# Graph attention, adjacency convolutions and normalisation on a 6250-node graph

A Trainium2 kernel in raw Bass, and a series of changes to it. Each change is traced through the code, then its result is given.

The kernel is written with explicit semaphores: one SBUF arena of 53000 fp32 columns per partition, eight PSUM banks, and one program per engine. SP loads edge windows and stores results, Pool gathers table rows for each edge by indirect DMA, DVE builds one-hot rows, segment scans and normalisations, PE does the matmuls, and ACT evacuates banks and applies `Exp`, `Tanh` and `Sqrt`. Most phases run 25 rounds of five groups in `Fori` loops, with two to five buffer slots per stage. Semaphores count loads, uses, stores and evacuations, and the engines wait for thresholds computed from the round, group or turn, and the layer. Windows with more than 384 edges are finished by separate overflow loops.

## The inputs

The reference program's inputs, by name, type and shape:

~~~text
x: float32 [6250, 64]
src: int32 [200000]
dst: int32 [200000]
edge_attr_32: float32 [200000, 32]
edge_weight: float32 [200000]
L0_gnn_W1: float32 [64, 256]
L0_gnn_al1: float32 [4, 64]
L0_gnn_ar1: float32 [4, 64]
L0_gnn_b1: float32 [4, 64]
L0_gnn_W2: float32 [64, 256]
L0_gnn_al2: float32 [4, 64]
L0_gnn_ar2: float32 [4, 64]
L0_gnn_b2: float32 [4, 64]
L1_gnn_W0: float32 [64, 64]
L1_gnn_b0: float32 [64]
L1_gnn_W1: float32 [64, 64]
L1_gnn_b1: float32 [64]
L1_gnn_W2: float32 [64, 64]
L1_gnn_b2: float32 [64]
L1_gnn_Wf: float32 [256, 64]
L1_gnn_bf: float32 [64]
L3_gnn_W1: float32 [64, 64]
L3_gnn_b1: float32 [64]
L3_gnn_We1: float32 [32, 64]
L3_gnn_be1: float32 [64]
L3_gnn_bias1: float32 [64]
L3_gnn_W2: float32 [64, 64]
L3_gnn_b2: float32 [64]
L3_gnn_We2: float32 [32, 64]
L3_gnn_be2: float32 [64]
L3_gnn_bias2: float32 [64]
L3_gnn_g1: float32 [64]
L3_gnn_beta1: float32 [64]
L3_gnn_g2: float32 [64]
L3_gnn_beta2: float32 [64]
~~~

## The kernel

This version passes the check below. Parts that the changes do not touch are left out, as marked.

~~~python
import numpy as np
import concourse.bass as bass
from concourse import mybir
from contextlib import ExitStack
F32 = mybir.dt.float32
I32 = mybir.dt.int32
F16 = mybir.dt.float16
BF16 = mybir.dt.bfloat16
ALU = mybir.AluOpType
ACT = mybir.ActivationFunctionType
AX = mybir.AxisListType
N = 6250
E = 200000
F = 64
H = 4
ED = 32
P = 128
EC = 1568
EP = P * EC
GB = 16
NB = EC // GB
WN = 10
WG = 5
NG = 5
GN = WN * WG
BN = GN * NG
NT = BN // 2
T = N // NT
B = N // BN
NW = N // WN
NGR = N // GN
CH = 3
CAP = CH * P
KEY = 512
REC = 6
REC2 = 2 * H + 1
XC = F + 1 + H
EF = ED + 2
AGG = F + 1
QC = 1 + 2 * F
NQ = 5
QT = T // NQ
BIG = 1.0e30
RND = 12582912.0
LN_EPS = 1e-05
BN_EPS = 1e-05
def build(nc, a):
    ctx = ExitStack()
    with ctx:
        def dram(name, shape, dt=F32):
            return nc.dram_tensor(name, shape, dt, kind="Internal").ap()
        def sem(name):
            return ctx.enter_context(nc.semaphore(name))
# ... lines 54 to 64 left out
        SB = 53000
        arena = ctx.enter_context(nc.sbuf_tensor("arena", [P, SB], F32))
        top = [0]
        def at(off, parts, *dims):
            n = int(np.prod(dims))
            assert off + n <= SB, (off, n)
            v = arena[0:parts, off:off + n]
            if len(dims) == 1:
                return v
            names = "abcde"[:len(dims)]
            return v.rearrange(f"p ({' '.join(names)}) -> p {' '.join(names)}",
                               **{names[i]: dims[i] for i in range(1, len(dims))})
        def new(parts, *dims):
            off = top[0]
            top[0] += (int(np.prod(dims)) + 7) // 8 * 8
            return at(off, parts, *dims)
# ... lines 81 to 152 left out
        dst_i = new(P, EC).bitcast(I32)
        dst_f = new(P, EC)
        pen = new(P, EC + 1)
        scan_b = new(P, EC)
        edge_dst = new(P, 2).bitcast(I32)
        edge_f = new(P, 2)
        pens = new(P, 5)
        ends = new(P, 6, H)
        rows_t = new(H, 4, P)
        chain = new(H, 2, P)
        carry = new(H, 2, P)
        carry_e = new(P, 2, H)
        penf = new(P, 2, EC)
        assert top[0] <= SB, top[0]
        top[0] = sc_top
        RC = EC // 8
# ... lines 169 to 212 left out
        bank = [ctx.enter_context(nc.psum_tensor(f"bank{i}", [P, 512], F32)) for i in range(8)]
        def bc(ap, axis, n):
            v = ap.unsqueeze(axis)
            shape = list(v.shape)
            shape[axis] = n
            return v.to_broadcast(shape)
        S = {}
        def s(name):
            if name not in S:
                S[name] = sem(name)
            return S[name]
        for names in (
            "consts_made pool_const edges_loaded heads_loaded weights_loaded x_loaded rec_made rec_stored "
            "ptr_rows_wanted ptr_rows_here ptr_made ptr_out ptr_back items_made items_out items_back xT_loaded "
            "v_made wgat_cleared wgat_loaded el_psum table_made table_stored er_stored idx_copied el_copied "
            "onehot_made adj_psum adj_evacuated seg_evacuated ov_loaded ov_onehot ov_psum ov_added "
            "ov_stored scan_loaded ends_made ends_t chain_in chain_made chain_t carry_back rec2_made "
            "logits_made exp_made rhs_made win_psum win_evac ga_loaded ga_logits ga_exp ga_rhs ga_psum ga_added "
            "ga_stored gw_loaded gat_psum gat_y gat_tanh gat_h gat_hT gat_hTc gat_v gat_xt "
            "gat_done gat_sum conv_w we_made pn_copied pn_psum pn_evac out_stored ln_var ln_std "
            "passed_sp passed_pool cv_input cv_self cv_agg cv_aggc cv_y cv_ev cv_yT cv_yTc cv_f cv_done bn_sum bn_mean bn_var bn_std "
        ).split():
            s(names)
        gathered = [sem(f"gathered{i}") for i in range(2)]
        rec2_stored = [sem(f"rec2_stored{i}") for i in range(2)]
        rows_stored = [sem(f"rows_stored{i}") for i in range(2)]
        adj_loaded = [sem(f"adj_loaded{i}") for i in range(NG)]
        adj_used = [sem(f"adj_used{i}") for i in range(NG)]
        adj_stored = [sem(f"adj_stored{i}") for i in range(3)]
        win_loaded = [sem(f"win_loaded{i}") for i in range(NG)]
        win_used = [sem(f"win_used{i}") for i in range(NG)]
# ... lines 244 to 249 left out
        def edge_rows(dram_ap, off):
            return dram_ap[bass.ds(off, CAP), :].rearrange("(p c) f -> p (c f)", c=CH)
        def nodes(dram_ap):
            return dram_ap.rearrange("(t p) f -> p t f", p=NT)
        def flat(ap):
            k = len(ap.shape) - 1
            if k == 1:
                return ap
            names = "abcde"[:k]
            return ap.rearrange(f"p {' '.join(names)} -> p ({' '.join(names)})")
        def wait_reg(eng, semaphore, value):
            eng.wait_ge(semaphore, value)
            eng.sem_inc(s(f"passed_{'sp' if eng is nc.sync else 'pool'}"), 1)
        def prep_sync(sp):
            sp.dma_start(src_idx, a["src"]).then_inc(s("edges_loaded"), 16)
            sp.dma_start(tmp[0].bitcast(I32), a["dst"].rearrange("a b -> (a b)").rearrange("(p c) -> p c", p=P)).then_inc(s("edges_loaded"), 16)
            sp.dma_start(tmp[1], a["edge_weight"]).then_inc(s("edges_loaded"), 16)
            sp.dma_start(x_sb, nodes(a["x"])).then_inc(s("x_loaded"), 16)
            sp.wait_ge(s("rec_made"), 1)
            sp.dma_start(rec_d.rearrange("(p c) f -> p (c f)", p=P), flat(rec_all)).then_inc(s("rec_stored"), 16)
            sp.wait_ge(s("rec_stored"), 16)
            sp.dma_start(heads.bitcast(I32), a["dst_heads"].partition_broadcast(NT) if False else a["dst_heads"].to_broadcast([NT, EC])).then_inc(s("heads_loaded"), 16)
            sp.dma_start(xT_sb, a["xT"]).then_inc(s("xT_loaded"), 16)
            sp.wait_ge(s("ptr_made"), 1)
            with nc.allow_non_contiguous_dma(reason="625 window starts"):
                sp.dma_start(ptr_d[0, 0:NW].rearrange("(c p) -> p c", p=NT), ptr_f).then_inc(s("ptr_out"), 16)
                sp.dma_start(ptri_d[0, 0:NW].rearrange("(c p) -> p c", p=NT), ptr_i).then_inc(s("ptr_out"), 16)
            sp.dma_start(ptr_d[:, NW:NW + 1], ptr_end).then_inc(s("ptr_out"), 16)
            sp.wait_ge(s("ptr_out"), 48)
            sp.dma_start(ptrb, ptr_d.to_broadcast([NT, NW + 1])).then_inc(s("ptr_back"), 16)
            sp.dma_start(ptr_row[:, 0:NW], ptri_d[:, 0:NW]).then_inc(s("ptr_back"), 16)
            sp.wait_ge(s("items_made"), 1)
            with nc.allow_non_contiguous_dma(reason="the overflow items"):
                for i in range(4):
                    sp.dma_start(items_d[i, :].rearrange("(c p) -> p c", p=NT), iti[:, i, :]).then_inc(s("items_out"), 16)
            sp.wait_ge(s("items_out"), 64)
            sp.dma_start(items, items_d.rearrange("i k -> (i k)").unsqueeze(0)).then_inc(s("items_back"), 16)
            sp.wait_ge(s("items_back"), 16)
        def logit_weights_sync(sp):
            for l in range(2):
                sp.dma_start(wv[:, l, :], a[f"L0_gnn_W{l + 1}"]).then_inc(s("weights_loaded"), 16)
                for i, n in enumerate(("al", "ar")):
                    sp.dma_start(alr[:, 2 * l + i, :], a[f"L0_gnn_{n}{l + 1}"].rearrange("h f -> (h f)").unsqueeze(0).to_broadcast([F, H * F])).then_inc(s("weights_loaded"), 16)
        def gat_weights_sync(sp, layer):
            if layer:
                sp.wait_ge(s("gat_done"), 1)
            else:
                sp.wait_ge(s("wgat_cleared"), 1)
            sp.dma_start(wgat[0:F, :, 0:F], a[f"L0_gnn_W{layer + 1}"].rearrange("k (h f) -> k h f", h=H)).then_inc(s("wgat_loaded"), 16)
            sp.dma_start(gbias, a[f"L0_gnn_b{layer + 1}"].rearrange("h f -> (h f)").unsqueeze(0).to_broadcast([NT, H * F])).then_inc(s("wgat_loaded"), 16)
        def table_sync(sp, layer):
            sp.wait_ge(s("table_made"), layer + 1)
            sp.dma_start(nodes(table_d), xt).then_inc(s("table_stored"), 16)
            sp.dma_start(nodes(er_d), er_sb).then_inc(s("er_stored"), 16)
        def adj_sync(sp):
            with sp.Fori(0, B) as b:
                for g in range(NG):
                    wait_reg(sp, adj_used[g], b * 2)
                    for w in range(WG):
                        off = sp.value_load(ptr_row[0:1, bass.ds(b * (NG * WG) + g * WG + w, 1)], min_val=0, max_val=EP - CAP)
                        sp.dma_start(rec_sl[:, g, w, :], edge_rows(rec_d, off)).then_inc(adj_loaded[g], 16)
                        sp.dma_start(ef_sl[:, g, w, :], edge_rows(a["edge_features"], off)).then_inc(adj_loaded[g], 16)
        def adj_window(d, group, node):
            return d[bass.ds(group, 1), :, :, bass.ds(node, WN)].rearrange("a p t n -> p (a t) n")
        def item(eng, row, k, top_):
            return eng.value_load(items[0:1, bass.ds(k + row * NW, 1)], min_val=0, max_val=top_)
        def adj_overflow_sync(sp):
# ... lines 317 to 319 left out
            with sp.If(count > 0):
                with sp.Fori(0, count) as k:
# ... lines 322 to 329 left out
                    for i, d in enumerate((adj_w_d, adj_c_d)):
                        sp.dma_start(adj_window(d, group, node), ov_adj[:, i, :].rearrange("p (t n) -> p t n", n=WN)).then_inc(s("ov_stored"), 16)
                    sp.wait_ge(s("ov_stored"), k * 32 + 32)
        def scan_sync(sp, layer):
            sp.wait_ge(s("win_evac"), layer * NGR)
            if layer == 0:
                for i, n in enumerate((2, 2, 1)):
                    sp.wait_ge(adj_stored[i], 32 * B * n)
                sp.wait_ge(s("seg_evacuated"), NGR)
            else:
                sp.wait_ge(s("gat_done"), 1)
            sp.dma_start(dst_i, a["dst"].rearrange("a b -> (a b)").rearrange("(p c) -> p c", p=P)).then_inc(s("scan_loaded"), 16)
            dflat = a["dst"].rearrange("a b -> (a b)")
            with nc.allow_non_contiguous_dma(reason="one neighbour per partition"):
                sp.dma_start(edge_dst[1:P, 0:1], dflat[EC - 1:EP - 1].rearrange("(p c) -> p c", c=EC)[:, 0:1]).then_inc(s("scan_loaded"), 16) if False else \
                    sp.dma_start(edge_dst[1:P, 0:1], dflat[EC - 1:EC - 1 + (P - 1) * EC].rearrange("(p c) -> p c", c=EC)[:, 0:1]).then_inc(s("scan_loaded"), 16)
                sp.dma_start(edge_dst[0:P - 1, 1:2], dflat[EC:EP].rearrange("(p c) -> p c", c=EC)[:, 0:1]).then_inc(s("scan_loaded"), 16)
                sp.dma_start(edge_dst[0:1, 0:1], dflat[EP - 1:EP].unsqueeze(0)).then_inc(s("scan_loaded"), 16)
                sp.dma_start(edge_dst[P - 1:P, 1:2], dflat[0:1].unsqueeze(0)).then_inc(s("scan_loaded"), 16)
            for c in range(8):
                sp.wait_ge(s("rec2_made"), layer * 8 + c + 1)
                sp.dma_start(rec2_d.rearrange("(p c) f -> p (c f)", p=P)[:, c * RC * REC2:(c + 1) * RC * REC2],
                             flat(rec2_c[:, c % 2])).then_inc(rec2_stored[c % 2], 16)
        def win_sync(sp, layer):
            for i in range(2):
                sp.wait_ge(rec2_stored[i], 16 * 4 * (layer + 1))
            sp.wait_ge(s("er_stored"), 16 * (layer + 1))
            for i in range(2):
                sp.wait_ge(rows_stored[i], 16 * (NB // 2) * (layer + 1))
            with sp.Fori(0, B) as b:
                for g in range(NG):
                    wait_reg(sp, win_used[g], b * 2 + layer * 2 * B)
                    for w in range(WG):
                        off = sp.value_load(ptr_row[0:1, bass.ds(b * (NG * WG) + g * WG + w, 1)], min_val=0, max_val=EP - CAP)
                        sp.dma_start(rec2_sl[:, g, w, :], edge_rows(rec2_d, off)).then_inc(win_loaded[g], 16)
                        sp.dma_start(rows_sl[:, g, w, :], edge_rows(rows_d, off)).then_inc(win_loaded[g], 16)
                    sp.dma_start(er_sl[:, g, :], er_d[bass.ds(b * BN + g * GN, GN), :].rearrange("n h -> (n h)").unsqueeze(0).to_broadcast([P, GN * H])).then_inc(win_loaded[g], 16)
            for g in range(NG):
                sp.wait_ge(win_stored[g], 16 * B * (layer + 1))
        def agg_window(node):
            return agg_d[:, :, bass.ds(node, WN)]
        def win_overflow_sync(sp, layer):
            count = sp.value_load(n_items, min_val=0, max_val=NW)
            with sp.If(count > 0):
                with sp.Fori(0, count) as k:
# ... lines 375 to 378 left out
                    sp.dma_start(rows_sl[:, 0, 0, :], edge_rows(rows_d, off)).then_inc(s("ga_loaded"), 16)
                    sp.dma_start(er_sl[:, 0, 0:WN * H], er_d[bass.ds(node, WN), :].rearrange("n h -> (n h)").unsqueeze(0).to_broadcast([P, WN * H])).then_inc(s("ga_loaded"), 16)
                    sp.dma_start(ov_agg.rearrange("p (h n) -> p h n", h=H), agg_window(node)).then_inc(s("ga_loaded"), 16)
                    sp.wait_ge(s("ga_added"), ga_base(sp, layer) + k + 1)
                    sp.dma_start(agg_window(node), ov_agg.rearrange("p (h n) -> p h n", h=H)).then_inc(s("ga_stored"), 16)
                    sp.wait_ge(s("ga_stored"), (ga_base(sp, layer) + k) * 16 + 16)
        def ga_base(eng, layer):
            return eng.value_load(n_items, min_val=0, max_val=NW) if layer else 0
        def gat_sync(sp, layer):
            with sp.Fori(0, B // NG) as i:
                for u in range(NG):
                    sp.wait_ge(agg_used[u], i + layer * (B // NG))
                    sp.dma_start(agg_sl[:, u], agg_d[:, :, bass.ds(i * (NG * BN) + u * BN, BN)]).then_inc(agg_loaded[u], 16)
        def conv_weights_sync(sp):
# ... lines 393 to 399 left out
            for i, n in enumerate(("L1_gnn_b0", "L1_gnn_b1", "L1_gnn_b2", "L1_gnn_bf", "L3_gnn_b1", "L3_gnn_b2", "L3_gnn_bias1", "L3_gnn_bias2",
                                   "L3_gnn_g1", "L3_gnn_beta1", "L3_gnn_g2", "L3_gnn_beta2")):
                sp.dma_start(bconv[:, i, :], a[n].unsqueeze(0).to_broadcast([NT, F])).then_inc(q, 16)
            for i in range(2):
                sp.dma_start(we[0:ED, 1 + i * F:1 + (i + 1) * F], a[f"L3_gnn_We{i + 1}"]).then_inc(q, 16)
                sp.dma_start(bsum[ED:ED + 1, 0, i * F:(i + 1) * F], a[f"L3_gnn_b{i + 1}"].unsqueeze(0)).then_inc(q, 16)
                sp.dma_start(bsum[ED:ED + 1, 1, i * F:(i + 1) * F], a[f"L3_gnn_be{i + 1}"].unsqueeze(0)).then_inc(q, 16)
        CONV_W = 16 * (5 + 1 + 12 + 6)
        def conv_sync(sp, n, adj):
            with sp.Fori(0, B) as b:
                for q in range(NQ):
                    sp.wait_ge(cv_used[q], b + n * B)
                    sp.dma_start(adj_sl[:, q], adj[bass.ds(b * NG, NG), :, q * QT:(q + 1) * QT, :].rearrange("g p t n -> p g (t n)")).then_inc(cv_loaded[q], 16)
        @block.sync
        def _(sp):
# ... lines 415 to 431 left out
            for n, adj in enumerate((adj_w_d, adj_w_d, adj_w_d, adj_c_d, adj_c_d, adj_c_d)):
                if n == 0:
                    sp.wait_ge(s("pn_evac"), 1)
                conv_sync(sp, n, adj)
            sp.wait_ge(s("cv_done"), 7)
            sp.dma_start(nodes(a["out"]), x_sb).then_inc(s("out_stored"), 16)
            sp.wait_ge(s("out_stored"), 16)
        def consts_pool(pool):
            g = nc.gpsimd
            g.iota(iota_wn, [[1, WN]], base=0, channel_multiplier=0, allow_small_or_imprecise_dtypes=True)
# ... lines 442 to 445 left out
            g.memset(ones, 1.0)
            g.memset(ident, 0.0).then_inc(s("pool_const"), 1)
            g.memset(flip, 0.0).then_inc(s("pool_const"), 1)
            pool.wait_ge(s("pool_const"), 2)
            g.affine_select(out=ident, in_=ident, compare_op=ALU.not_equal, fill=1.0, base=0, pattern=[[-1, P]], channel_multiplier=1).then_inc(s("consts_made"), 1)
            g.affine_select(out=flip, in_=flip, compare_op=ALU.not_equal, fill=1.0, base=1 - P, pattern=[[1, P]], channel_multiplier=1).then_inc(s("consts_made"), 1)
            pool.wait_ge(s("rec_stored"), 16)
            g.iota(thr, [[WN * NT, 5]], base=0, channel_multiplier=WN, allow_small_or_imprecise_dtypes=True)
            g.iota(kid, [[NT, 5]], base=0, channel_multiplier=1, allow_small_or_imprecise_dtypes=True)
            g.iota(iota_nw, [[1, NW]], base=0, channel_multiplier=0, allow_small_or_imprecise_dtypes=True)
            g.memset(onesw, 1.0).then_inc(s("consts_made"), 1)
            pool.wait_ge(s("ptr_rows_wanted"), 1)
            for c in range(5):
                g.indirect_dma_start(rowd[:, c, :], None, a["dst"], bass.IndirectOffsetOnAxis(ap=rowi[:, c:c + 1], axis=0)).then_inc(s("ptr_rows_here"), 16)
        def gather_pool(pool, layer):
            g = nc.gpsimd
            base = layer * (NB // 2)
            def issue(slot, turn, batch):
                pool.wait_ge(rows_stored[slot], turn * 16)
                g.tensor_copy(gidx[:, slot, :], src_idx[:, bass.ds(batch * GB, GB)] if not isinstance(batch, int) else src_idx[:, batch * GB:(batch + 1) * GB]).then_inc(s("idx_copied"), 1)
                wait_reg(pool, s("idx_copied"), turn * 2 + slot + 1)
                for j in range(GB):
                    g.indirect_dma_start(gbuf[:, slot, j, :], None, table_d, bass.IndirectOffsetOnAxis(ap=gidx[:, slot, j:j + 1], axis=0)).then_inc(gathered[slot], 16)
            def finish(slot, turn, batch):
                pool.wait_ge(gathered[slot], turn * (16 * GB) + 16 * GB)
                cols = bass.ds(batch * GB, GB) if not isinstance(batch, int) else slice(batch * GB, (batch + 1) * GB)
                g.tensor_copy(el_e[:, :, cols], gbuf[:, slot, :, F + 1:XC].rearrange("p c h -> p h c")).then_inc(s("el_copied"), 1)
                dcols = bass.ds(batch * (GB * XC), GB * XC) if not isinstance(batch, int) else slice(batch * GB * XC, (batch + 1) * GB * XC)
                pool.wait_ge(s("el_copied"), turn * 2 + slot + 1)
                g.dma_start(rows_d.rearrange("(p c) f -> p (c f)", p=P)[:, dcols], flat(gbuf[:, slot])).then_inc(rows_stored[slot], 16)
            pool.wait_ge(s("table_stored"), 16 * (layer + 1))
            issue(0, base, 0)
            with pool.Fori(0, NB // 2 - 1) as i:
                issue(1, i + base, i * 2 + 1)
                finish(0, i + base, i * 2)
                issue(0, i + (base + 1), i * 2 + 2)
                finish(1, i + base, i * 2 + 1)
# ... lines 483 to 486 left out
        @block.gpsimd
        def _(pool):
            consts_pool(pool)
            pool.wait_ge(s("rec_made"), 1)
            gather_pool(pool, 0)
            pool.wait_ge(s("rec2_made"), 8)
            gather_pool(pool, 1)
        v = nc.vector
# ... lines 495 to 596 left out
        def table0_vector(d):
            d.wait_ge(s("x_loaded"), 16)
            v.tensor_copy(xt[:, :, 0:F], x_sb)
            v.memset(xt[:, :, F:F + 1], 1.0)
            d.wait_ge(s("el_psum"), 1)
            e = bank[7][0:NT, 0:T * 2 * H].rearrange("p (t k) -> p t k", k=2 * H)
            v.tensor_copy(xt[:, :, F + 1:XC], e[:, :, 0:H])
            v.tensor_copy(er_sb, e[:, :, H:2 * H])
            d.drain().then_inc(s("table_made"), 1)
        def one_hots(d, slot, rec, key, c):
            v.tensor_scalar(col_oh[:, slot, c, :], iota_key, key, None, ALU.is_equal)
            v.tensor_scalar(row_oh[:, slot, c, 3, :], iota_lo, rec[:, c * REC + 1:c * REC + 2], None, ALU.is_equal)
            for i in range(3):
                v.tensor_scalar(row_oh[:, slot, c, i, :], iota_lo, rec[:, c * REC + 1:c * REC + 2], rec[:, c * REC + 2 + i:c * REC + 3 + i], ALU.is_equal, ALU.mult)
        def keys(d, par, recs, wk, wn, nw):
            r = recs.rearrange("p w (c r) -> p w c r", r=REC)
            n = nw * CH
            v.tensor_tensor(ckey[:, par, 0:n].rearrange("p (w c) -> p w c", c=CH), r[:, :, :, 0], bc(wk, 2, CH), ALU.subtract)
            v.tensor_tensor(cdl[:, par, 0:n].rearrange("p (w c) -> p w c", c=CH), r[:, :, :, 5], bc(wn, 2, CH), ALU.subtract)
            d.drain()
            v.tensor_tensor(coh[:, par, 0:n, :], bc(cdl[:, par, 0:n], 2, WN), bc(iota_wn, 1, n), ALU.is_equal)
# ... lines 618 to 649 left out
        def scan_vector(d, layer):
            d.wait_ge(s("scan_loaded"), 80 * (layer + 1))
            v.tensor_copy(dst_f, dst_i)
            v.tensor_copy(edge_f, edge_dst)
# ... lines 654 to 675 left out
            v.tensor_copy(ends[:, 1, :], mx_e[:, :, 0])
            v.tensor_tensor(pens[:, 3:4], pens[:, 0:1], pens[:, 2:3], ALU.add)
            d.drain()
            v.tensor_copy(ends[:, 2, :], pens[:, 3:4].to_broadcast([P, H]))
            v.tensor_copy(ends[:, 4, :], pens[:, 0:1].to_broadcast([P, H]))
            v.tensor_copy(ends[:, 5, :], pens[:, 1:2].to_broadcast([P, H]))
            v.tensor_tensor(pens[:, 4:5], pens[:, 1:2], pens[:, 2:3], ALU.add)
            d.drain()
            v.tensor_copy(ends[:, 3, :], pens[:, 4:5].to_broadcast([P, H]))
            d.drain().then_inc(s("ends_made"), 1)
            d.wait_ge(s("ends_t"), layer + 1)
            v.tensor_copy(flat(rows_t), bank[6][0:H, 0:4 * P])
            d.drain()
            for i in range(2):
                v.tensor_tensor_scan(chain[:, i, :], rows_t[:, 2 + i, :], rows_t[:, i, :], -BIG, ALU.add, ALU.max)
# ... lines 691 to 694 left out
            v.tensor_copy(carry[:, 1, 0:P - 1], chain[:, 1, 0:P - 1][:, ::-1])
            d.drain().then_inc(s("chain_made"), 1)
            d.wait_ge(s("chain_t"), layer + 1)
            for i in range(2):
                v.tensor_tensor(carry_e[:, i, :], ends[:, 4 + i, :], bank[7][:, i * H:(i + 1) * H], ALU.add)
            d.drain()
            for h in range(H):
                for i in range(2):
                    v.scalar_tensor_tensor(mx_e[:, h, :], penf[:, i], carry_e[:, i, h:h + 1], mx_e[:, h, :], ALU.add, ALU.max)
                    d.drain()
            for c in range(8):
                if c >= 2:
                    d.wait_ge(rec2_stored[c % 2], 16 * (4 * layer + c // 2))
                cols = slice(c * RC, (c + 1) * RC)
                o = rec2_c[:, c % 2]
                if c == 0:
                    v.tensor_copy(scan_b, dst_f)
                    d.drain()
                v.tensor_copy(o[:, :, 0:H], el_e[:, :, cols].rearrange("p h c -> p c h"))
                v.tensor_copy(o[:, :, H:2 * H], mx_e[:, :, cols].rearrange("p h c -> p c h"))
                v.tensor_copy(o[:, :, 2 * H], scan_b[:, cols])
                d.drain().then_inc(s("rec2_made"), 1)
        def logits(d, par, recs, er, wn, nw):
            n = nw * CH
# ... lines 719 to 738 left out
        def weighted(par, n):
            v.tensor_tensor(grh[:, par, 0:n, :].rearrange("p n (h j) -> p n h j", h=H), bc(goh[:, par, 0:n, :], 2, H),
                            bc(gex[:, par, 0:n * H].rearrange("p (n h) -> p n h", h=H), 3, WN), ALU.mult)
        def win_vector(d, layer):
            ng = NG * B * layer
            def weigh(par, count):
                d.wait_ge(s("exp_made"), count)
                weighted(par, CH * WG)
                d.drain().then_inc(s("rhs_made"), 1)
# ... lines 748 to 920 left out
        def _(d):
# ... lines 922 to 940 left out
            v.tensor_tensor(xin, x_sb, bc(dinv, 2, F), ALU.mult)
            d.drain().then_inc(s("cv_done"), 1)
            conv_vector(d, 0, xin, hout)
            d.drain().then_inc(s("cv_done"), 1)
            conv_vector(d, 1, hout, xin)
            d.drain().then_inc(s("cv_done"), 1)
            conv_vector(d, 2, xin, None)
            v.tensor_tensor(x_sb, x_sb, facc, ALU.add)
# ... lines 949 to 951 left out
            layer_norm(d)
            d.drain().then_inc(s("cv_done"), 1)
            conv_vector(d, 3, x_sb, hout)
            v.tensor_copy(x_sb, hout)
            d.drain()
            layer_norm(d)
            d.drain().then_inc(s("cv_done"), 1)
            conv_vector(d, 4, x_sb, hout)
            batch_norm(d, hout, 0)
            d.drain().then_inc(s("cv_done"), 1)
            conv_vector(d, 5, hout, xin)
            batch_norm(d, xin, 1)
            v.tensor_tensor(x_sb, x_sb, xin, ALU.add)
            d.drain()
            layer_norm(d)
            d.drain().then_inc(s("cv_done"), 1)
        mm = nc.tensor.matmul
        def prep_tensor(pe):
            pe.wait_ge(s("xT_loaded"), 16)
            pe.wait_ge(s("v_made"), 1)
            for t in range(T):
                last = mm(bank[7][0:NT, t * 2 * H:(t + 1) * 2 * H], lhsT=xT_sb[:, t * NT:(t + 1) * NT], rhs=vw[:, 0, :], start=True, stop=True)
            last.then_inc(s("el_psum"), 1)
        def adj_window_mms(slot, g, w, wb, cb, seg, oh, seg_done=None):
            for c in range(CH):
                last = mm(seg, lhsT=ef_sl[:, g, w, c * EF:(c + 1) * EF], rhs=oh[:, c, :], start=(c == 0), stop=(c == CH - 1))
            if seg_done is not None:
                last.then_inc(seg_done, 1)
            for c in range(CH):
                for i in range(3):
                    mm(wb, lhsT=row_oh[:, slot, c, i, :], rhs=col_oh[:, slot, c, :], start=(c == 0 and i == 0), stop=(c == CH - 1 and i == 2))
            for c in range(CH):
                last = mm(cb, lhsT=row_oh[:, slot, c, 3, :], rhs=col_oh[:, slot, c, :], start=(c == 0), stop=(c == CH - 1))
            return last
        def adj_tensor(pe):
            with pe.Fori(0, B) as b:
                for g in range(NG):
                    pe.wait_ge(adj_loaded[g], b * (32 * WG) + 32 * WG)
                    pe.wait_ge(s("seg_evacuated"), b * NG + max(0, g - 1))
                    for w in range(WG):
                        n = g * WG + w
                        pe.wait_ge(s("adj_evacuated"), b * (NG * WG) + max(0, n - 1))
                        pe.wait_ge(s("onehot_made"), b * (NG * WG) + (n + 1))
                        pair = 2 * (n % 2)
                        last = adj_window_mms(n % 2, g, w, bank[pair][:, 0:T * WN], bank[pair + 1][:, 0:T * WN],
                                              bank[4 + g % 2][0:EF, w * WN:(w + 1) * WN], coh[:, g % 2, w * CH:(w + 1) * CH, :],
                                              adj_used[g] if w == WG - 1 else None)
                        last.then_inc(s("adj_psum"), 1)
        def adj_overflow_tensor(pe):
            count = pe.value_load(n_items, min_val=0, max_val=NW)
            with pe.If(count > 0):
                with pe.Fori(0, count) as k:
                    pe.wait_ge(s("ov_loaded"), k * 64 + 64)
                    pe.wait_ge(s("ov_onehot"), k + 1)
                    adj_window_mms(0, 0, 0, bank[0][:, 0:T * WN], bank[1][:, 0:T * WN], bank[4][0:EF, 0:WN], coh[:, 0, 0:CH, :]).then_inc(s("ov_psum"), 1)
        def scan_tensor(pe, layer):
            pe.wait_ge(s("ends_made"), layer + 1)
            for i in range(4):
                last = mm(bank[6][0:H, i * P:(i + 1) * P], lhsT=ends[:, i, :], rhs=flip if i % 2 else ident, start=True, stop=True)
            last.then_inc(s("ends_t"), 1)
            pe.wait_ge(s("chain_made"), layer + 1)
            for i in range(2):
                last = mm(bank[7][:, i * H:(i + 1) * H], lhsT=carry[:, i, :], rhs=ident[0:H, 0:H], start=True, stop=True)
            last.then_inc(s("chain_t"), 1)
        def win_tensor(pe, layer):
            ng = NG * B * layer
            with pe.Fori(0, B) as b:
                for g in range(NG):
                    pe.wait_ge(win_loaded[g], b * (16 * 11) + 16 * 11 * (B * layer + 1))
                    pe.wait_ge(s("win_evac"), b * NG + (ng + max(0, g - 1)))
                    pe.wait_ge(s("rhs_made"), b * NG + (ng + g + 1))
                    for w in range(WG):
                        for c in range(CH):
                            last = mm(bank[g % 2][0:AGG, w * H * WN:(w + 1) * H * WN], lhsT=rows_sl[:, g, w, c * XC:c * XC + AGG],
                                      rhs=grh[:, g % 2, c * WG + w, :], start=(c == 0), stop=(c == CH - 1))
                    last.then_inc(s("win_psum"), 1)
        def win_overflow_tensor(pe, layer):
            count = pe.value_load(n_items, min_val=0, max_val=NW)
            with pe.If(count > 0):
                with pe.Fori(0, count) as k:
                    kk = ga_base(pe, layer) + k
                    pe.wait_ge(s("ga_rhs"), kk + 1)
                    for c in range(CH):
                        last = mm(bank[0][0:AGG, 0:H * WN], lhsT=rows_sl[:, 0, 0, c * XC:c * XC + AGG], rhs=grh[:, 0, c, :], start=(c == 0), stop=(c == CH - 1))
                    last.then_inc(s("ga_psum"), 1)
# ... lines 1037 to 1058 left out
        def per_node_tensor(pe):
            pe.wait_ge(s("we_made"), 1)
            with pe.Fori(0, B) as b:
                pe.wait_ge(s("pn_copied"), b + 1)
                pe.wait_ge(s("pn_evac"), b)
                for half in range(2):
                    last = mm(bank[0][0:NT, half * QC:(half + 1) * QC], lhsT=segb[:, half * NT:(half + 1) * NT], rhs=we, start=True, stop=True)
                last.then_inc(s("pn_psum"), 1)
        def conv_tensor(pe, n, x_in):
            w = (wconv[:, n, :] if n < 3 else ident[0:F, 0:F] if n == 3 else wconv[:, n - 1, :])
            pe.wait_ge(s("cv_done"), n + 1)
            with pe.Fori(0, B) as b:
                k = b + n * B
                agg = bank[0][0:F, 0:BN]
                for q in range(NQ):
                    pe.wait_ge(cv_loaded[q], b * 16 + 16 * (n * B + 1))
                    for t in range(QT):
                        last = mm(agg.rearrange("p (g n) -> p g n", n=GN), lhsT=x_in[:, q * QT + t, :], rhs=adj_sl[0:NT, q, :, t * GN:(t + 1) * GN],
                                  start=(q == 0 and t == 0), stop=False)
                    last.then_inc(cv_used[q], 1)
                pe.wait_ge(s("cv_self"), k + 1)
                for half in range(2):
                    last = mm(bank[0][0:F, half * NT:(half + 1) * NT], lhsT=xd[:, 0, half, :], rhs=ident[0:NT, 0:NT], start=False, stop=(half == 1))
                last.then_inc(s("cv_agg"), 1)
                pe.wait_ge(s("cv_aggc"), k + 1)
                for half in range(2):
                    last = mm(bank[2][0:NT, half * F:(half + 1) * F], lhsT=aggs[:, half * NT:(half + 1) * NT], rhs=w, start=True, stop=True)
                last.then_inc(s("cv_y"), 1)
                pe.wait_ge(s("cv_ev"), k + 1)
                if n < 3:
                    for i in range(2 if n == 0 else 1):
                        for half in range(2):
                            last = mm(bank[3 + i][0:F, half * NT:(half + 1) * NT], lhsT=xd[:, 1, half, :] if i else yc[:, 0, half, :], rhs=ident[0:NT, 0:NT], start=True, stop=True)
                    last.then_inc(s("cv_yT"), 1)
                    pe.wait_ge(s("cv_yTc"), k + 1)
                    for half in range(2):
                        for i in range(2 if n == 0 else 1):
                            last = mm(bank[5][0:NT, half * F:(half + 1) * F], lhsT=yT[:, i, half * NT:(half + 1) * NT], rhs=wf[:, 0 if i else n + 1, :],
                                      start=(i == 0), stop=(n > 0 or i == 1))
                    last.then_inc(s("cv_f"), 1)
        def batch_norm_tensor(pe, l):
            for i in range(2):
                pe.wait_ge(s("bn_sum"), 2 * l + i + 1)
                mm(bank[6][0:NT, 0:F], lhsT=ones[0:NT, 0:NT], rhs=stat[:, 0, :], start=True, stop=True).then_inc(s("bn_mean"), 1)
        @block.tensor
        def _(pe):
# ... lines 1105 to 1116 left out
                if n >= 4:
                    batch_norm_tensor(pe, n - 4)
        act_ = nc.scalar.activation
        def adj_scalar(act):
            act.wait_ge(s("items_back"), 16)
            act.wait_ge(s("el_psum"), 1)
            with act.Fori(0, B) as b:
                for g in range(NG):
                    st = g % 3
                    act.wait_ge(adj_stored[st], b * (32 * (2, 2, 1)[st]) + 32 * (g >= 3))
                    for w in range(WG):
                        n = g * WG + w
                        act.wait_ge(s("adj_psum"), b * (NG * WG) + (n + 1))
                        for i in range(2):
                            last = act_(stage[:, st, i, :, w * WN:(w + 1) * WN], bank[2 * (n % 2) + i][:, 0:T * WN].rearrange("p (t n) -> p t n", n=WN), ACT.Copy)
                        last.then_inc(s("adj_evacuated"), 1)
                    group = b * NG + g
                    act_(seg_t[:, bass.ds(group * GN, GN)], bank[4 + g % 2][0:EF, 0:GN], ACT.Copy).then_inc(s("seg_evacuated"), 1)
                    act.wait_ge(s("adj_evacuated"), b * (NG * WG) + (g + 1) * WG)
                    for i, d in enumerate((adj_w_d, adj_c_d)):
                        act.dma_start(d[bass.ds(group, 1), :, :, :].rearrange("a p t n -> p (a t n)"), flat(stage[:, st, i])).then_inc(adj_stored[st], 16)
        def win_scalar(act, layer):
            ng = NG * B * layer
            with act.Fori(0, B) as b:
                for g in range(NG):
                    par = g % 2
                    act.wait_ge(s("logits_made"), b * NG + (ng + g + 1))
                    act_(gex[:, par, :], gd[:, par, :], ACT.Exp).then_inc(s("exp_made"), 1)
                    act.wait_ge(win_stored[g], b * 16 + 16 * B * layer)
                    act.wait_ge(s("win_psum"), b * NG + (ng + g + 1))
                    act_(gst[:, g].rearrange("p h (w j) -> p w h j", j=WN), bank[par][0:AGG, 0:WG * H * WN].rearrange("p (w h j) -> p w h j", w=WG, h=H), ACT.Copy).then_inc(s("win_evac"), 1)
                    act.wait_ge(s("win_evac"), b * NG + (ng + g + 1))
                    act.sem_inc(win_used[g], 1)
                    act.dma_start(agg_d[:, :, bass.ds(b * BN + g * GN, GN)], gst[:, g]).then_inc(win_stored[g], 16)
        def win_overflow_scalar(act, layer):
            count = act.value_load(n_items, min_val=0, max_val=NW)
            with act.If(count > 0):
                with act.Fori(0, count) as k:
                    kk = ga_base(act, layer) + k
                    act.wait_ge(s("ga_logits"), kk + 1)
                    act_(gex[:, 0, 0:CH * H], gd[:, 0, 0:CH * H], ACT.Exp).then_inc(s("ga_exp"), 1)
        def gat_scalar(act, layer):
            base = layer * B
            if layer:
                return
            with act.Fori(0, B) as n:
                act.wait_ge(s("gat_y"), n + 1)
                act_(flat(yt), flat(yv), ACT.Tanh).then_inc(s("gat_tanh"), 1)
                act.wait_ge(s("gat_hT"), n + 1)
                act_(hT, bank[4][0:F, 0:BN], ACT.Copy).then_inc(s("gat_hTc"), 1)
        std_count = [0]
        def std_scalar(act):
            std_count[0] += 1
            act.wait_ge(s("ln_var"), std_count[0])
            act_(colm[:, 2, :], colm[:, 1, :], ACT.Sqrt).then_inc(s("ln_std"), 1)
        def per_node_scalar(act):
            act.wait_ge(s("we_made"), 1)
            with act.Fori(0, B) as b:
                act.wait_ge(s("pn_psum"), b)
                act_(segb, seg_t[:, bass.ds(b * BN, BN)], ACT.Copy).then_inc(s("pn_copied"), 1)
        def conv_scalar(act, n):
            with act.Fori(0, B) as b:
                k = b + n * B
                act.wait_ge(s("cv_agg"), k + 1)
                act_(aggs, bank[0][0:F, 0:BN], ACT.Copy).then_inc(s("cv_aggc"), 1)
                if n < 3:
                    act.wait_ge(s("cv_yT"), k + 1)
                    for i in range(2 if n == 0 else 1):
                        last = act_(yT[:, i, :], bank[3 + i][0:F, 0:BN], ACT.Copy)
                    last.then_inc(s("cv_yTc"), 1)
        @block.scalar
        def _(act):
# ... lines 1189 to 1196 left out
            for n in range(6):
# ... lines 1198 to 1200 left out
                if n >= 4:
                    act.wait_ge(s("bn_var"), n - 3)
                    act_(stat[:, 3, :], stat[:, 2, :], ACT.Sqrt).then_inc(s("bn_std"), 1)
            std_scalar(act)
_OUT = ((N, F), "float32")
def kernel(**inputs):
# ... lines 1207 to 1226 left out
    for k, v in g.items():
        arrays[f"in_{k}"] = v
        aps[k] = nc.dram_tensor(f"in_{k}", v.shape, mybir.dt.from_np(v.dtype), kind="ExternalInput").ap()
    aps["out"] = nc.dram_tensor("out_0", _OUT[0], F32, kind="ExternalOutput").ap()
# ... lines 1231 to 1234 left out
~~~

## The check

Each version is built for the chip and then run in the instruction-level simulator with its race detector on. The run must end, and the outputs must be finite and agree with the reference within bounds. A version can fail by a data race (a PSUM bank conflict among them), a semaphore race, a deadlock, NaN or inf, wrong values, a read of memory that it has not written, or a refusal by the build. The simulator fills memory that was never written with NaN and refuses most reads of bytes that still belong to an earlier tile.

## Change 1, to the kernel above

~~~diff
--- before.py
+++ after.py
@@ -226,15 +226,14 @@
             "ptr_rows_wanted ptr_rows_here ptr_made ptr_out ptr_back items_made items_out items_back xT_loaded "
             "v_made wgat_cleared wgat_loaded el_psum table_made table_stored er_stored idx_copied el_copied "
             "onehot_made adj_psum adj_evacuated seg_evacuated ov_loaded ov_onehot ov_psum ov_added "
-            "ov_stored scan_loaded ends_made ends_t chain_in chain_made chain_t carry_back rec2_made "
+            "ov_stored scan_loaded ends_made ends_t chain_in chain_made chain_t carry_back rec2_made rec2_stored "
             "logits_made exp_made rhs_made win_psum win_evac ga_loaded ga_logits ga_exp ga_rhs ga_psum ga_added "
             "ga_stored gw_loaded gat_psum gat_y gat_tanh gat_h gat_hT gat_hTc gat_v gat_xt "
             "gat_done gat_sum conv_w we_made pn_copied pn_psum pn_evac out_stored ln_var ln_std "
-            "passed_sp passed_pool cv_input cv_self cv_agg cv_aggc cv_y cv_ev cv_yT cv_yTc cv_f cv_done bn_sum bn_mean bn_var bn_std "
+            "cv_input cv_self cv_agg cv_aggc cv_y cv_ev cv_yT cv_yTc cv_f cv_done bn_sum bn_mean bn_var bn_std "
         ).split():
             s(names)
         gathered = [sem(f"gathered{i}") for i in range(2)]
-        rec2_stored = [sem(f"rec2_stored{i}") for i in range(2)]
         rows_stored = [sem(f"rows_stored{i}") for i in range(2)]
         adj_loaded = [sem(f"adj_loaded{i}") for i in range(NG)]
         adj_used = [sem(f"adj_used{i}") for i in range(NG)]
@@ -257,9 +256,6 @@
                 return ap
             names = "abcde"[:k]
             return ap.rearrange(f"p {' '.join(names)} -> p ({' '.join(names)})")
-        def wait_reg(eng, semaphore, value):
-            eng.wait_ge(semaphore, value)
-            eng.sem_inc(s(f"passed_{'sp' if eng is nc.sync else 'pool'}"), 1)
         def prep_sync(sp):
             sp.dma_start(src_idx, a["src"]).then_inc(s("edges_loaded"), 16)
             sp.dma_start(tmp[0].bitcast(I32), a["dst"].rearrange("a b -> (a b)").rearrange("(p c) -> p c", p=P)).then_inc(s("edges_loaded"), 16)
@@ -304,7 +300,7 @@
         def adj_sync(sp):
             with sp.Fori(0, B) as b:
                 for g in range(NG):
-                    wait_reg(sp, adj_used[g], b * 2)
+                    sp.wait_ge(adj_used[g], b * 2)
                     for w in range(WG):
                         off = sp.value_load(ptr_row[0:1, bass.ds(b * (NG * WG) + g * WG + w, 1)], min_val=0, max_val=EP - CAP)
                         sp.dma_start(rec_sl[:, g, w, :], edge_rows(rec_d, off)).then_inc(adj_loaded[g], 16)
@@ -349,16 +345,15 @@
             for c in range(8):
                 sp.wait_ge(s("rec2_made"), layer * 8 + c + 1)
                 sp.dma_start(rec2_d.rearrange("(p c) f -> p (c f)", p=P)[:, c * RC * REC2:(c + 1) * RC * REC2],
-                             flat(rec2_c[:, c % 2])).then_inc(rec2_stored[c % 2], 16)
+                             flat(rec2_c[:, c % 2])).then_inc(s("rec2_stored"), 16)
         def win_sync(sp, layer):
-            for i in range(2):
-                sp.wait_ge(rec2_stored[i], 16 * 4 * (layer + 1))
+            sp.wait_ge(s("rec2_stored"), 16 * 8 * (layer + 1))
             sp.wait_ge(s("er_stored"), 16 * (layer + 1))
             for i in range(2):
                 sp.wait_ge(rows_stored[i], 16 * (NB // 2) * (layer + 1))
             with sp.Fori(0, B) as b:
                 for g in range(NG):
-                    wait_reg(sp, win_used[g], b * 2 + layer * 2 * B)
+                    sp.wait_ge(win_used[g], b * 2 + layer * 2 * B)
                     for w in range(WG):
                         off = sp.value_load(ptr_row[0:1, bass.ds(b * (NG * WG) + g * WG + w, 1)], min_val=0, max_val=EP - CAP)
                         sp.dma_start(rec2_sl[:, g, w, :], edge_rows(rec2_d, off)).then_inc(win_loaded[g], 16)
@@ -463,7 +458,8 @@
             def issue(slot, turn, batch):
                 pool.wait_ge(rows_stored[slot], turn * 16)
                 g.tensor_copy(gidx[:, slot, :], src_idx[:, bass.ds(batch * GB, GB)] if not isinstance(batch, int) else src_idx[:, batch * GB:(batch + 1) * GB]).then_inc(s("idx_copied"), 1)
-                wait_reg(pool, s("idx_copied"), turn * 2 + slot + 1)
+                pool.wait_ge(s("idx_copied"), turn * 2 + slot + 1)
+                pool.wait_ge(s("table_stored"), 16 * (layer + 1))
                 for j in range(GB):
                     g.indirect_dma_start(gbuf[:, slot, j, :], None, table_d, bass.IndirectOffsetOnAxis(ap=gidx[:, slot, j:j + 1], axis=0)).then_inc(gathered[slot], 16)
             def finish(slot, turn, batch):
@@ -473,7 +469,6 @@
                 dcols = bass.ds(batch * (GB * XC), GB * XC) if not isinstance(batch, int) else slice(batch * GB * XC, (batch + 1) * GB * XC)
                 pool.wait_ge(s("el_copied"), turn * 2 + slot + 1)
                 g.dma_start(rows_d.rearrange("(p c) f -> p (c f)", p=P)[:, dcols], flat(gbuf[:, slot])).then_inc(rows_stored[slot], 16)
-            pool.wait_ge(s("table_stored"), 16 * (layer + 1))
             issue(0, base, 0)
             with pool.Fori(0, NB // 2 - 1) as i:
                 issue(1, i + base, i * 2 + 1)
@@ -704,7 +699,7 @@
                     d.drain()
             for c in range(8):
                 if c >= 2:
-                    d.wait_ge(rec2_stored[c % 2], 16 * (4 * layer + c // 2))
+                    d.wait_ge(s("rec2_stored"), 16 * (8 * layer + c - 1))
                 cols = slice(c * RC, (c + 1) * RC)
                 o = rec2_c[:, c % 2]
                 if c == 0:
@@ -1078,7 +1073,7 @@
                     last.then_inc(cv_used[q], 1)
                 pe.wait_ge(s("cv_self"), k + 1)
                 for half in range(2):
-                    last = mm(bank[0][0:F, half * NT:(half + 1) * NT], lhsT=xd[:, 0, half, :], rhs=ident[0:NT, 0:NT], start=False, stop=(half == 1))
+                    last = mm(bank[0][0:F, half * NT:(half + 1) * NT], lhsT=xd[:, 0, half, :], rhs=ident[0:NT, 0:NT], start=False, stop=True)
                 last.then_inc(s("cv_agg"), 1)
                 pe.wait_ge(s("cv_aggc"), k + 1)
                 for half in range(2):
~~~

The change drops `wait_reg` and its `passed_` semaphores, moves the `table_stored` wait into `issue`, merges the two `rec2_stored` semaphores into one, and sets `stop=True` on both `cv_self` matmuls. Two things are to be checked: whether `rec2_stored` at `16 * (8 * layer + c - 1)` proves the store from `rec2_c[:, c % 2]` landed, and whether `bank[0]` accumulates correctly with both halves stopped.

`scan_vector` fills `rec2_c[:, c % 2]` and closes each chunk with `d.drain().then_inc(s("rec2_made"), 1)`. SP stores chunk `c` once `rec2_made` reaches `layer * 8 + c + 1`, without waiting for the store before it. In layer 0, DVE comes to `c = 2` with `rec2_made` at 2, so stores 0 and 1 may both be in flight. Both now add 16 to one `rec2_stored`, and the wait is for `16 * (0 + 2 - 1)`, which is 16.

The Trainium skill's "DMA: Bandwidth & Descriptors" says that each engine posts its own +1, and that two DMAs in flight on one semaphore fill each other's count. Eight engines done with both stores and eight done with neither also give 16. DVE then overwrites half 0 of `rec2_c` while store 0 still reads it.

The `bank[0]` group opens with one `start=True` matmul over all 250 columns. The flag behind `stop` changes no written bit, so on the chip each self matmul still adds to its 125 columns. The version breaks at the `rec2_stored` wait.

Verdict: it fails with a semaphore race.

Result: the version failed with a semaphore race.

~~~text
SemaphoreRace: DVE (I-4297) waits for semaphore $143 rec2_stored >= 16, which can be met by SP (I-836) (incremented it to 16) and also by SP (I-838) (incremented it to 32): on hardware the wait may pass after either.
~~~

## Change 2, to the kernel above

This one passes the check and is taken as given; some later changes start from it.

~~~diff
--- before.py
+++ after.py
@@ -226,11 +226,11 @@
             "ptr_rows_wanted ptr_rows_here ptr_made ptr_out ptr_back items_made items_out items_back xT_loaded "
             "v_made wgat_cleared wgat_loaded el_psum table_made table_stored er_stored idx_copied el_copied "
             "onehot_made adj_psum adj_evacuated seg_evacuated ov_loaded ov_onehot ov_psum ov_added "
-            "ov_stored scan_loaded ends_made ends_t chain_in chain_made chain_t carry_back rec2_made "
+            "ov_stored scan_loaded ends_made ends_t chain_in chain_made chain_t carry_back rec2_made rec2_stored "
             "logits_made exp_made rhs_made win_psum win_evac ga_loaded ga_logits ga_exp ga_rhs ga_psum ga_added "
             "ga_stored gw_loaded gat_psum gat_y gat_tanh gat_h gat_hT gat_hTc gat_v gat_xt "
             "gat_done gat_sum conv_w we_made pn_copied pn_psum pn_evac out_stored ln_var ln_std "
-            "passed_sp passed_pool cv_input cv_self cv_agg cv_aggc cv_y cv_ev cv_yT cv_yTc cv_f cv_done bn_sum bn_mean bn_var bn_std "
+            "cv_input cv_self cv_agg cv_aggc cv_y cv_ev cv_yT cv_yTc cv_f cv_done bn_sum bn_mean bn_var bn_std "
         ).split():
             s(names)
         gathered = [sem(f"gathered{i}") for i in range(2)]
@@ -257,9 +257,6 @@
                 return ap
             names = "abcde"[:k]
             return ap.rearrange(f"p {' '.join(names)} -> p ({' '.join(names)})")
-        def wait_reg(eng, semaphore, value):
-            eng.wait_ge(semaphore, value)
-            eng.sem_inc(s(f"passed_{'sp' if eng is nc.sync else 'pool'}"), 1)
         def prep_sync(sp):
             sp.dma_start(src_idx, a["src"]).then_inc(s("edges_loaded"), 16)
             sp.dma_start(tmp[0].bitcast(I32), a["dst"].rearrange("a b -> (a b)").rearrange("(p c) -> p c", p=P)).then_inc(s("edges_loaded"), 16)
@@ -304,7 +301,7 @@
         def adj_sync(sp):
             with sp.Fori(0, B) as b:
                 for g in range(NG):
-                    wait_reg(sp, adj_used[g], b * 2)
+                    sp.wait_ge(adj_used[g], b * 2)
                     for w in range(WG):
                         off = sp.value_load(ptr_row[0:1, bass.ds(b * (NG * WG) + g * WG + w, 1)], min_val=0, max_val=EP - CAP)
                         sp.dma_start(rec_sl[:, g, w, :], edge_rows(rec_d, off)).then_inc(adj_loaded[g], 16)
@@ -358,7 +355,7 @@
                 sp.wait_ge(rows_stored[i], 16 * (NB // 2) * (layer + 1))
             with sp.Fori(0, B) as b:
                 for g in range(NG):
-                    wait_reg(sp, win_used[g], b * 2 + layer * 2 * B)
+                    sp.wait_ge(win_used[g], b * 2 + layer * 2 * B)
                     for w in range(WG):
                         off = sp.value_load(ptr_row[0:1, bass.ds(b * (NG * WG) + g * WG + w, 1)], min_val=0, max_val=EP - CAP)
                         sp.dma_start(rec2_sl[:, g, w, :], edge_rows(rec2_d, off)).then_inc(win_loaded[g], 16)
@@ -463,7 +460,8 @@
             def issue(slot, turn, batch):
                 pool.wait_ge(rows_stored[slot], turn * 16)
                 g.tensor_copy(gidx[:, slot, :], src_idx[:, bass.ds(batch * GB, GB)] if not isinstance(batch, int) else src_idx[:, batch * GB:(batch + 1) * GB]).then_inc(s("idx_copied"), 1)
-                wait_reg(pool, s("idx_copied"), turn * 2 + slot + 1)
+                pool.wait_ge(s("idx_copied"), turn * 2 + slot + 1)
+                pool.wait_ge(s("table_stored"), 16 * (layer + 1))
                 for j in range(GB):
                     g.indirect_dma_start(gbuf[:, slot, j, :], None, table_d, bass.IndirectOffsetOnAxis(ap=gidx[:, slot, j:j + 1], axis=0)).then_inc(gathered[slot], 16)
             def finish(slot, turn, batch):
@@ -473,7 +471,6 @@
                 dcols = bass.ds(batch * (GB * XC), GB * XC) if not isinstance(batch, int) else slice(batch * GB * XC, (batch + 1) * GB * XC)
                 pool.wait_ge(s("el_copied"), turn * 2 + slot + 1)
                 g.dma_start(rows_d.rearrange("(p c) f -> p (c f)", p=P)[:, dcols], flat(gbuf[:, slot])).then_inc(rows_stored[slot], 16)
-            pool.wait_ge(s("table_stored"), 16 * (layer + 1))
             issue(0, base, 0)
             with pool.Fori(0, NB // 2 - 1) as i:
                 issue(1, i + base, i * 2 + 1)
~~~

## Change 3, to the kernel above

~~~diff
--- before.py
+++ after.py
@@ -260,6 +260,11 @@
         def wait_reg(eng, semaphore, value):
             eng.wait_ge(semaphore, value)
             eng.sem_inc(s(f"passed_{'sp' if eng is nc.sync else 'pool'}"), 1)
+        def rounds(eng, count, peel=True):
+            if peel:
+                yield 0
+            with eng.Fori(int(peel), count) as i:
+                yield i
         def prep_sync(sp):
             sp.dma_start(src_idx, a["src"]).then_inc(s("edges_loaded"), 16)
             sp.dma_start(tmp[0].bitcast(I32), a["dst"].rearrange("a b -> (a b)").rearrange("(p c) -> p c", p=P)).then_inc(s("edges_loaded"), 16)
@@ -302,7 +307,7 @@
             sp.dma_start(nodes(table_d), xt).then_inc(s("table_stored"), 16)
             sp.dma_start(nodes(er_d), er_sb).then_inc(s("er_stored"), 16)
         def adj_sync(sp):
-            with sp.Fori(0, B) as b:
+            for b in rounds(sp, B):
                 for g in range(NG):
                     wait_reg(sp, adj_used[g], b * 2)
                     for w in range(WG):
@@ -984,7 +989,7 @@
                 last = mm(cb, lhsT=row_oh[:, slot, c, 3, :], rhs=col_oh[:, slot, c, :], start=(c == 0), stop=(c == CH - 1))
             return last
         def adj_tensor(pe):
-            with pe.Fori(0, B) as b:
+            for b in rounds(pe, B):
                 for g in range(NG):
                     pe.wait_ge(adj_loaded[g], b * (32 * WG) + 32 * WG)
                     pe.wait_ge(s("seg_evacuated"), b * NG + max(0, g - 1))
@@ -998,6 +1003,8 @@
                                               adj_used[g] if w == WG - 1 else None)
                         last.then_inc(s("adj_psum"), 1)
         def adj_overflow_tensor(pe):
+            pe.wait_ge(s("adj_evacuated"), NW)
+            pe.wait_ge(s("seg_evacuated"), NGR)
             count = pe.value_load(n_items, min_val=0, max_val=NW)
             with pe.If(count > 0):
                 with pe.Fori(0, count) as k:
@@ -1015,7 +1022,7 @@
             last.then_inc(s("chain_t"), 1)
         def win_tensor(pe, layer):
             ng = NG * B * layer
-            with pe.Fori(0, B) as b:
+            for b in rounds(pe, B, layer == 0):
                 for g in range(NG):
                     pe.wait_ge(win_loaded[g], b * (16 * 11) + 16 * 11 * (B * layer + 1))
                     pe.wait_ge(s("win_evac"), b * NG + (ng + max(0, g - 1)))
@@ -1067,7 +1074,7 @@
         def conv_tensor(pe, n, x_in):
             w = (wconv[:, n, :] if n < 3 else ident[0:F, 0:F] if n == 3 else wconv[:, n - 1, :])
             pe.wait_ge(s("cv_done"), n + 1)
-            with pe.Fori(0, B) as b:
+            for b in rounds(pe, B, False):
                 k = b + n * B
                 agg = bank[0][0:F, 0:BN]
                 for q in range(NQ):
@@ -1120,7 +1127,7 @@
         def adj_scalar(act):
             act.wait_ge(s("items_back"), 16)
             act.wait_ge(s("el_psum"), 1)
-            with act.Fori(0, B) as b:
+            for b in rounds(act, B):
                 for g in range(NG):
                     st = g % 3
                     act.wait_ge(adj_stored[st], b * (32 * (2, 2, 1)[st]) + 32 * (g >= 3))
@@ -1137,7 +1144,7 @@
                         act.dma_start(d[bass.ds(group, 1), :, :, :].rearrange("a p t n -> p (a t n)"), flat(stage[:, st, i])).then_inc(adj_stored[st], 16)
         def win_scalar(act, layer):
             ng = NG * B * layer
-            with act.Fori(0, B) as b:
+            for b in rounds(act, B, layer == 0):
                 for g in range(NG):
                     par = g % 2
                     act.wait_ge(s("logits_made"), b * NG + (ng + g + 1))
~~~

The change adds a `rounds` generator that can run round 0 outside `Fori`, uses it in several sync, tensor and scalar loops, and adds two waits to `adj_overflow_tensor`. Two things are to be checked: whether peeled and looped rounds together keep every semaphore threshold and address of the full loop, and whether `adj_evacuated` and `seg_evacuated` reach `NW` and `NGR` without the overflow matmuls.

With `peel` true, `rounds` yields the integer 0 and then the index of a `Fori` from 1 to `count`. `B` is 25, so 1 + 24 rounds run. Thresholds and addresses are linear in `b`: `adj_loaded[g]` is awaited at 160 in round 0 and 320 in round 1, matching ten loads of 16 per group and round. With `peel` false, as in `conv_tensor` and layer 1 of the window loops, the old `Fori(0, count)` remains. Each semaphore is raised as often as before, so engines whose loops stay whole meet the same totals.

The new waits stand on PE. `adj_scalar` raises `adj_evacuated` once per window, 25 × 25 = 625 = `NW`, and `seg_evacuated` once per group, 5 × 25 = 125 = `NGR`. Its loop waits only for `adj_psum`, which `adj_tensor` raises 625 times, and for its own DMAs and evacuations. The overflow matmuls raise only `ov_psum`, which `adj_scalar` never awaits, so no circle forms. The waits also put ACT's reads of banks 0, 1 and 4 ahead of the overflow matmuls.

Verdict: it passes the check.

Result: the version passed the check.

## Change 4, on top of change 2

~~~diff
--- before.py
+++ after.py
@@ -226,7 +226,7 @@
             "ptr_rows_wanted ptr_rows_here ptr_made ptr_out ptr_back items_made items_out items_back xT_loaded "
             "v_made wgat_cleared wgat_loaded el_psum table_made table_stored er_stored idx_copied el_copied "
             "onehot_made adj_psum adj_evacuated seg_evacuated ov_loaded ov_onehot ov_psum ov_added "
-            "ov_stored scan_loaded ends_made ends_t chain_in chain_made chain_t carry_back rec2_made rec2_stored "
+            "ov_stored scan_loaded ends_made ends_t chain_in chain_made chain_t carry_back rec2_made "
             "logits_made exp_made rhs_made win_psum win_evac ga_loaded ga_logits ga_exp ga_rhs ga_psum ga_added "
             "ga_stored gw_loaded gat_psum gat_y gat_tanh gat_h gat_hT gat_hTc gat_v gat_xt "
             "gat_done gat_sum conv_w we_made pn_copied pn_psum pn_evac out_stored ln_var ln_std "
@@ -676,9 +676,9 @@
             v.tensor_copy(ends[:, 2, :], pens[:, 3:4].to_broadcast([P, H]))
             v.tensor_copy(ends[:, 4, :], pens[:, 0:1].to_broadcast([P, H]))
             v.tensor_copy(ends[:, 5, :], pens[:, 1:2].to_broadcast([P, H]))
-            v.tensor_tensor(pens[:, 4:5], pens[:, 1:2], pens[:, 2:3], ALU.add)
-            d.drain()
-            v.tensor_copy(ends[:, 3, :], pens[:, 4:5].to_broadcast([P, H]))
+            v.tensor_tensor(pens[:, 3:4], pens[:, 1:2], pens[:, 2:3], ALU.add)
+            d.drain()
+            v.tensor_copy(ends[:, 3, :], pens[:, 3:4].to_broadcast([P, H]))
             d.drain().then_inc(s("ends_made"), 1)
             d.wait_ge(s("ends_t"), layer + 1)
             v.tensor_copy(flat(rows_t), bank[6][0:H, 0:4 * P])
~~~

The change writes the second sum in `scan_vector` to `pens[:, 3:4]` instead of `pens[:, 4:5]`, and removes the `rec2_stored` name from the semaphore list. Two things are to be checked: whether the copy into `ends[:, 2, :]` has finished reading `pens[:, 3:4]` before the second sum overwrites it, and whether every remaining use of `rec2_stored` refers to the two-entry list.

The first sum goes into `pens[:, 3:4]`, a `d.drain()` follows, and `v.tensor_copy(ends[:, 2, :], pens[:, 3:4].to_broadcast([P, H]))` reads it. Copies into `ends[:, 4, :]` and `ends[:, 5, :]` come next, and then the second sum, which now writes `pens[:, 3:4]` too. Between the reading copy and that write there is no drain and no semaphore wait. The last drain before the write stands ahead of the reading copy, so it covers the first sum but not that read.

The second sum is therefore an unsynchronised write over bytes that an earlier DVE instruction reads, and the race detector refuses it. This is the check's rule: "VectorE: DVE Perf Modes" in the Trainium skill measures a same-engine read after write, which one intervening DVE op removes, and here two copies separate a read from a later write, so it shows no harm on a chip.

`scan_sync`, `win_sync` and `scan_vector` all index `rec2_stored[...]`, the two-entry list. Dropping the name removes only an unused semaphore. The race on `pens` decides.

Verdict: it fails with a data race.

Result: the version failed with a data race.

~~~text
RaceCondition: Single-core race (core 0)
WRITE(arena) without proper synchronization with prior op READ(arena) which is DVE instruction #9855, but this WRITE is only synchronized with DVE instructions through #9854.
Prior Instruction I-4250 : DVE TensorCopy out=[dt.float32@arena_set+47912:[[53000, 128], [1, 4]]] in=[dt.float32@arena_set+47899:[[53000, 128], [0, 4]]] 
Current Instruction I-4253 : DVE TensorTensor out=[dt.float32@arena_set+47899:[[53000, 128], [1, 1]]] in=[dt.float32@arena_set+47897:[[53000, 128], [1, 1]], dt.float32@arena_set+47898:[[53000, 128], [1, 1]]] op=AluOpType.add 
  Fil
~~~

## Change 5, on top of change 2

~~~diff
--- before.py
+++ after.py
@@ -156,7 +156,7 @@
         scan_b = new(P, EC)
         edge_dst = new(P, 2).bitcast(I32)
         edge_f = new(P, 2)
-        pens = new(P, 5)
+        pens = new(P, 4)
         ends = new(P, 6, H)
         rows_t = new(H, 4, P)
         chain = new(H, 2, P)
@@ -234,7 +234,6 @@
         ).split():
             s(names)
         gathered = [sem(f"gathered{i}") for i in range(2)]
-        rec2_stored = [sem(f"rec2_stored{i}") for i in range(2)]
         rows_stored = [sem(f"rows_stored{i}") for i in range(2)]
         adj_loaded = [sem(f"adj_loaded{i}") for i in range(NG)]
         adj_used = [sem(f"adj_used{i}") for i in range(NG)]
@@ -346,10 +345,9 @@
             for c in range(8):
                 sp.wait_ge(s("rec2_made"), layer * 8 + c + 1)
                 sp.dma_start(rec2_d.rearrange("(p c) f -> p (c f)", p=P)[:, c * RC * REC2:(c + 1) * RC * REC2],
-                             flat(rec2_c[:, c % 2])).then_inc(rec2_stored[c % 2], 16)
+                             flat(rec2_c[:, c % 2])).then_inc(s("rec2_stored"), 16)
         def win_sync(sp, layer):
-            for i in range(2):
-                sp.wait_ge(rec2_stored[i], 16 * 4 * (layer + 1))
+            sp.wait_ge(s("rec2_stored"), 16 * 8 * (layer + 1))
             sp.wait_ge(s("er_stored"), 16 * (layer + 1))
             for i in range(2):
                 sp.wait_ge(rows_stored[i], 16 * (NB // 2) * (layer + 1))
@@ -676,9 +674,9 @@
             v.tensor_copy(ends[:, 2, :], pens[:, 3:4].to_broadcast([P, H]))
             v.tensor_copy(ends[:, 4, :], pens[:, 0:1].to_broadcast([P, H]))
             v.tensor_copy(ends[:, 5, :], pens[:, 1:2].to_broadcast([P, H]))
-            v.tensor_tensor(pens[:, 4:5], pens[:, 1:2], pens[:, 2:3], ALU.add)
-            d.drain()
-            v.tensor_copy(ends[:, 3, :], pens[:, 4:5].to_broadcast([P, H]))
+            v.tensor_tensor(pens[:, 3:4], pens[:, 1:2], pens[:, 2:3], ALU.add)
+            d.drain()
+            v.tensor_copy(ends[:, 3, :], pens[:, 3:4].to_broadcast([P, H]))
             d.drain().then_inc(s("ends_made"), 1)
             d.wait_ge(s("ends_t"), layer + 1)
             v.tensor_copy(flat(rows_t), bank[6][0:H, 0:4 * P])
@@ -701,7 +699,7 @@
                     d.drain()
             for c in range(8):
                 if c >= 2:
-                    d.wait_ge(rec2_stored[c % 2], 16 * (4 * layer + c // 2))
+                    d.wait_ge(s("rec2_stored"), 16 * (8 * layer + c - 1))
                 cols = slice(c * RC, (c + 1) * RC)
                 o = rec2_c[:, c % 2]
                 if c == 0:
@@ -1075,7 +1073,7 @@
                     last.then_inc(cv_used[q], 1)
                 pe.wait_ge(s("cv_self"), k + 1)
                 for half in range(2):
-                    last = mm(bank[0][0:F, half * NT:(half + 1) * NT], lhsT=xd[:, 0, half, :], rhs=ident[0:NT, 0:NT], start=False, stop=(half == 1))
+                    last = mm(bank[0][0:F, half * NT:(half + 1) * NT], lhsT=xd[:, 0, half, :], rhs=ident[0:NT, 0:NT], start=False, stop=True)
                 last.then_inc(s("cv_agg"), 1)
                 pe.wait_ge(s("cv_aggc"), k + 1)
                 for half in range(2):
~~~

The change narrows `pens` to four columns, reuses `pens[:, 3:4]` for both sums, merges the two `rec2_stored` semaphores into one, and sets `stop=True` on both `cv_self` matmuls. Two things are to be checked: whether `ends[:, 2, :]` is copied before `pens[:, 3:4]` is rewritten, and whether each merged `rec2_stored` threshold in `scan_vector` proves the reused half of `rec2_c` was stored.

`pens` now has columns 0 to 3, and both sums use column 3. The copy into `ends[:, 2, :]` reads `pens[:, 3:4]` after a `d.drain()`. Two more copies, into `ends[:, 4, :]` and `ends[:, 5, :]`, follow, and then the second sum writes `pens[:, 3:4]`. The next drain comes after that write, so nothing synchronises it with the read in the first copy: a write-after-read race inside DVE. The two intervening copies on a FIFO engine mean that this one breaks the detector's rule rather than a value known to be lost on a chip.

The merged `rec2_stored` holds a second fault. At `c = 2` of layer 0 the wait is for 16, while stores 0 and 1, each worth 16, may both be in flight. Partial counts from both can reach 16 before store 0 has finished reading half 0 of `rec2_c`.

DVE runs the `pens` lines before the `for c in range(8)` loop, so the race on `pens[:, 3:4]` is met first and ends the check.

Verdict: it fails with a data race.

Result: the version failed with a data race.

~~~text
RaceCondition: Single-core race (core 0)
WRITE(arena) without proper synchronization with prior op READ(arena) which is DVE instruction #9855, but this WRITE is only synchronized with DVE instructions through #9854.
Prior Instruction I-4248 : DVE TensorCopy out=[dt.float32@arena_set+47912:[[53000, 128], [1, 4]]] in=[dt.float32@arena_set+47899:[[53000, 128], [0, 4]]] 
Current Instruction I-4251 : DVE TensorTensor out=[dt.float32@arena_set+47899:[[53000, 128], [1, 1]]] in=[dt.float32@arena_set+47897:[[53000, 128], [1, 1]], dt.float32@arena_set+47898:[[53000, 128], [1, 1]]] op=AluOpType.add 
  Fil
~~~
